# A change to a kernel

A Trainium2 kernel in Tile for eight cores. Each change is traced through the code before it is run; then its result is given, and at the end why.

## The inputs

From the reference program:

~~~python
kernel_name = 'mk_conv_preact_d2_conv_nchw256_r4_8675ad'
~~~

The reference program's inputs, by name, type and shape, before any split over the cores:

~~~text
x: bfloat16 [32, 64, 56, 56]
L0_conv_weight: bfloat16 [64, 64, 3, 3]
L0_conv_scale: bfloat16 [64]
L1_conv_v_reduce: bfloat16 [16, 64]
L1_conv_g_reduce: bfloat16 [16]
L1_conv_b_reduce: bfloat16 [16]
L1_conv_bn_gamma: bfloat16 [16]
L1_conv_bn_beta: bfloat16 [16]
L1_conv_bn_mean: bfloat16 [16]
L1_conv_bn_var: bfloat16 [16]
L1_conv_v_span: bfloat16 [784, 16]
L1_conv_g_span: bfloat16 [784]
L1_conv_b_span: bfloat16 [784]
~~~

## The kernel

This version passes the check below.

~~~python
import contextlib
import numpy as np
import ml_dtypes
from concourse import bass, mybir
from concourse.libnrt import PhysicalAddress, logical_to_physical_core_id, get_dma_mask_from_physical
BF = mybir.dt.bfloat16
F32 = mybir.dt.float32
AF = mybir.ActivationFunctionType
OP = mybir.AluOpType
E = mybir.EngineType
NP = 119
NQ = 117
NPC = 19
CHUNKS = [(0, 0, 1), (0, 1, 2), (0, 3, 3), (0, 6, 2), (1, 0, 3), (1, 3, 3), (1, 6, 1), (1, 7, 1)]
MAXR = 3
EPS = 1e-5
def input_shard_spec():
    return {"x": (("core_a", "core_b", "hbm"), None, None, None)}
def kernel(tc, ins, outs):
    nc = tc.nc
    out = outs[0]
    x = ins["x"]
    ident_d = nc.inline_tensor(np.eye(128, dtype=np.float32).astype(ml_dtypes.bfloat16), name="c_ident")
    pa = np.zeros((128, 128), np.float32)
    pb = np.zeros((128, 2, 128), np.float32)
    for i in range(128):
        for j in range(128):
            if i // 2 == j // 2:
                pa[i, j] = 0.5
            if (i % 64) // 2 == (j % 64) // 2:
                pb[i, j // 64, j] = 0.25
    pair_d = nc.inline_tensor(np.concatenate([pa, pb.reshape(128, 256)], axis=1), name="c_pair")
    e17 = np.zeros((17, NP), np.float32)
    mk = np.zeros((NP, 7), np.float32)
    for f in range(7):
        for j in range(17):
            e17[j, f * 17 + j] = 1.0
            mk[f * 17 + j, 6 - f] = 1.0
    e17_d = nc.inline_tensor(e17, name="c_e17")
    mk_d = nc.inline_tensor(mk, name="c_mask")
    Wp = nc.dram_tensor("wp_tab", [11, 16, 19 * 17], BF)
    Xd = [nc.dram_tensor(f"xpatch{P}", [3, 1241, 128], BF) for P in range(2)]
    recv = [nc.dram_tensor(f"recv{k}", [7, 128, 392 * n], BF) for k, (P, r0, n) in enumerate(CHUNKS)]
    with contextlib.ExitStack() as st:
        cpool = st.enter_context(tc.tile_pool(name="const", bufs=1))
        xpool = st.enter_context(tc.tile_pool(name="xp", bufs=1))
        wk = st.enter_context(tc.tile_pool(name="wk", bufs=2))
        xtp = st.enter_context(tc.tile_pool(name="xt", bufs=2))
        up = st.enter_context(tc.tile_pool(name="u", bufs=3))
        pu = st.enter_context(tc.psum_pool(name="pu", bufs=3))
        po = st.enter_context(tc.psum_pool(name="po", bufs=2))
        xin = [xpool.tile([128, 56, 56], BF, name=f"xin{P}") for P in range(2)]
        for P in range(2):
            for h in range(2):
                nc.sync.dma_start(out=xin[P][:, 28 * h:28 * h + 28, :].rearrange("p h w -> p (h w)"),
                                  in_=x[2 * P:2 * P + 2, :, 28 * h:28 * h + 28, :].rearrange("b c h w -> (b c) (h w)"))
        pair = cpool.tile([128, 384], F32, name="pair")
        nc.scalar.dma_start(out=pair[:, :128], in_=pair_d[:, :128])
        cw = cpool.tile([64, 64, 9], BF, name="cw")
        nc.scalar.dma_start(out=cw[:], in_=ins["L0_conv_weight"][:].rearrange("o i kh kw -> o i (kh kw)"))
        csc = cpool.tile([64, 1], BF, name="csc")
        nc.scalar.dma_start(out=csc[:], in_=ins["L0_conv_scale"][:].rearrange("(p o) -> p o", o=1))
        ident = cpool.tile([128, 128], BF, name="ident")
        nc.scalar.dma_start(out=ident[:], in_=ident_d[:])
        epst = cpool.tile([128, 2], F32, name="epst")
        nc.vector.memset(epst[:, 0:1], EPS)
        nc.scalar.activation(out=epst[:, 1:2], in_=epst[:, 0:1], func=AF.Sqrt)
        vs = cpool.tile([112, 7, 16], BF, name="vs")
        nc.sync.dma_start(out=vs[:], in_=ins["L1_conv_v_span"][:].rearrange("(ki q) j -> q ki j", ki=7))
        gs = cpool.tile([112, 7], BF, name="gs")
        nc.sync.dma_start(out=gs[:], in_=ins["L1_conv_g_span"][:].rearrange("(ki q) -> q ki", ki=7), allow_slow_non_contiguous=True)
        bs = cpool.tile([112, 7], BF, name="bs")
        nc.sync.dma_start(out=bs[:], in_=ins["L1_conv_b_span"][:].rearrange("(ki q) -> q ki", ki=7), allow_slow_non_contiguous=True)
        vr = cpool.tile([16, 64], BF, name="vr")
        nc.sync.dma_start(out=vr[:], in_=ins["L1_conv_v_reduce"][:])
        sm = cpool.tile([16, 6], BF, name="sm")
        for i, n in enumerate(("g_reduce", "b_reduce", "bn_gamma", "bn_beta", "bn_mean", "bn_var")):
            nc.sync.dma_start(out=sm[:, i:i + 1], in_=ins["L1_conv_" + n][:].rearrange("(p o) -> p o", o=1))
        e17t = cpool.tile([17, NP], F32, name="e17t")
        nc.sync.dma_start(out=e17t[:], in_=e17_d[:])
        mask = cpool.tile([NP, 7], F32, name="mask")
        nc.sync.dma_start(out=mask[:], in_=mk_d[:])
        nc.sync.dma_start(out=pair[:, 128:], in_=pair_d[:, 128:])
        xs = [[xpool.tile([128, 30, 58], BF, name=f"xs{P}{h}") for h in range(2)] for P in range(2)]
        x1n = [xpool.tile([128, 56, 60], BF, name=f"x1n{P}") for P in range(2)]
        x1 = [xpool.tile([128, 56, 56], BF, name=f"x1_{P}") for P in range(2)]
        for P in range(2):
            for h in range(2):
                nc.gpsimd.memset(xs[P][h][:, 29 * h:29 * h + 1, :], 0.0)
                nc.gpsimd.memset(xs[P][h][:, :, 0:58:57], 0.0)
        zt = cpool.tile([128, 384], BF, name="zt")
        nc.gpsimd.memset(zt[:], 0.0)
        for P in range(2):
            nc.gpsimd.memset(x1n[P][:, :, 56:60], 0.0)
        zv = zt[:].rearrange("p (w c) -> p w c", w=3)
        nc.gpsimd.dma_start(out=Wp[0:2].rearrange("k g f -> (k g) f"), in_=zt[:32, :323])
        nc.gpsimd.dma_start(out=Wp[9:11].rearrange("k g f -> (k g) f"), in_=zt[:32, :323])
        for P in range(2):
            nc.gpsimd.dma_start(out=Xd[P][:, 0:61, :].rearrange("w r c -> r w c"), in_=zv[:61])
            nc.gpsimd.dma_start(out=Xd[P][:, 1181:1241, :].rearrange("w r c -> r w c"), in_=zv[:60])
        sgw = cpool.tile([64, 9, 2, 64], BF, name="sgw")
        dsc = cpool.tile([64, 64], BF, name="dsc")
        wc = cpool.tile([128, 9, 64], BF, name="wc")
        def conv_weights():
            for h in range(2):
                nc.scalar.activation(out=sgw[:, :, h, :], in_=cw[:].rearrange("o i k -> o k i"), func=AF.Sign)
            nc.vector.tensor_tensor(out=dsc[:], in0=ident[:64, :64], in1=csc[:, 0:1].to_broadcast([64, 64]), op=OP.mult)
            ptw = pu.tile([128, 2, 512], F32, name="pu_t")
            for k in range(9):
                nc.tensor.matmul(ptw[:, k // 8, (k % 8) * 64:(k % 8) * 64 + 64], lhsT=sgw[:, k, :, :].rearrange("o h i -> o (h i)"),
                                 rhs=dsc[:], start=True, stop=True)
            nc.vector.tensor_copy(out=wc[:].rearrange("p k o -> p (k o)"), in_=ptw[:].rearrange("p a b -> p (a b)")[:, :576])
        R = {}
        load = [0.0, 0.0]
        sums = [cpool.tile([128, 2], F32, name=f"sums{P}") for P in range(2)]
        negm = [cpool.tile([128, 1], F32, name=f"negm{P}") for P in range(2)]
        def mean(P):
            for h in range(2):
                nc.vector.tensor_scalar(out=x1[P][:, 28 * h:28 * h + 28, :], in0=xin[P][:, 28 * h:28 * h + 28, :], scalar1=1.0, scalar2=0.0,
                                        op0=OP.mult, op1=OP.add, accum_out=sums[P][:, h:h + 1])
            pm = po.tile([128, 512], F32, name="po_t")
            for h in range(2):
                nc.tensor.matmul(pm[:, :1], lhsT=pair[:, 0:128], rhs=sums[P][:, h:h + 1], start=(h == 0), stop=(h == 1))
            nc.vector.tensor_scalar(out=negm[P][:], in0=pm[:, :1], scalar1=-1.0 / 3136.0, scalar2=None, op0=OP.mult)
        def sign(P, h):
            for (o0, o1, r0) in (((1, 29, 0), (29, 30, 28)) if h == 0 else ((0, 29, 27),)):
                nc.scalar.activation(out=xs[P][h][:, o0:o1, 1:57], in_=xin[P][:, r0:r0 + o1 - o0, :], func=AF.Sign,
                                     bias=negm[P][:, :1], scale=1.0)
        stats = {}
        def conv(P, c):
            if c == 0:
                stats[P] = wk.tile([128, 2, 4, 6], F32, name="stats")
            h, l0 = c // 2, 14 * (c % 2)
            pc = pu.tile([128, 2, 512], F32, name="pu_t")
            for k in range(10):
                for b in range(2):
                    for s_ in range(2):
                        if k < 9:
                            kh, kw = k // 3, k % 3
                            lhsT = wc[64 * b:64 * b + 64, k, :]
                            rhs = xs[P][h][64 * b:64 * b + 64, l0 + 7 * s_ + kh:l0 + 7 * s_ + kh + 7, kw:kw + 56]
                        else:
                            lhsT = ident[64 * b:64 * b + 64, 64 * b:64 * b + 64]
                            rhs = xin[P][64 * b:64 * b + 64, 14 * c + 7 * s_:14 * c + 7 * s_ + 7, :]
                        nc.tensor.matmul(pc[64 * s_:64 * s_ + 64, b, :392], lhsT=lhsT, rhs=rhs, start=(k == 0), stop=(k == 9))
                yield
            for b in range(2):
                for s_ in range(2):
                    nc.scalar.copy(out=x1[P][64 * b:64 * b + 64, 14 * c + 7 * s_:14 * c + 7 * s_ + 7, :].rearrange("p h w -> p (h w)"),
                                   in_=pc[64 * s_:64 * s_ + 64, b, :392])
                nc.vector.bn_stats(out=stats[P][:, b, c, :], in_=pc[:, b, :392])
        def normalize(P):
            mv = wk.tile([128, 2, 2], F32, name="mv")
            for b in range(2):
                nc.vector.bn_aggr(out=mv[:, b, :], in_=stats[P][:, b].rearrange("p a b -> p (a b)"))
            msq = wk.tile([128, 2], F32, name="msq")
            nc.vector.tensor_tensor(out=msq[:], in0=mv[:, :, 0], in1=mv[:, :, 0], op=OP.mult)
            nc.vector.tensor_tensor(out=mv[:, :, 1], in0=mv[:, :, 1], in1=msq[:], op=OP.add)
            yield
            pm = po.tile([128, 512], F32, name="po_t")
            for b in range(2):
                nc.tensor.matmul(pm[:, :2], lhsT=pair[:, 128 + 128 * b:256 + 128 * b], rhs=mv[:, b, :], start=(b == 0), stop=(b == 1))
            g = wk.tile([128, 5], F32, name="g5")
            nc.vector.tensor_copy(out=g[:, 0:2], in_=pm[:, :2])
            nc.vector.scalar_tensor_tensor(out=g[:, 2:3], in0=g[:, 0:1], scalar=g[:, 0:1], in1=g[:, 1:2], op0=OP.mult, op1=OP.subtract)
            yield
            nc.scalar.activation(out=g[:, 2:3], in_=g[:, 2:3], func=AF.Sqrt, scale=-1.0, bias=epst[:, 0:1])
            yield
            nc.vector.reciprocal(out=g[:, 3:4], in_=g[:, 2:3])
            nc.vector.scalar_tensor_tensor(out=g[:, 4:5], in0=g[:, 0:1], scalar=-1.0, in1=g[:, 3:4], op0=OP.mult, op1=OP.mult)
            for h in range(2):
                (nc.vector if P == 0 else nc.gpsimd).tensor_scalar(out=x1n[P][:, 28 * h:28 * h + 28, 0:56], in0=x1[P][:, 28 * h:28 * h + 28, :],
                                        scalar1=g[:, 3:4], scalar2=g[:, 4:5], op0=OP.mult, op1=OP.add)
            yield
        def transposes(P, h):
            xf = x1n[P][:].rearrange("p h w -> p (h w)")
            pt2 = pu.tile([128, 2, 8, 128], BF, name="pu_t")
            pt1 = po.tile([128, 8, 128], BF, name="po_t")
            xts = wk.tile([112, 3, 5, 128], BF, name="xts")
            for b in range(3):
                pt = pt2[:, b] if b < 2 else pt1[:]
                for k in range(5):
                    o = 1680 * h + 3 * k + b
                    nc.tensor.transpose(pt[:112, k, :], xf[:, o:min(o + 15 * 112, 3360):15], ident[:])
                src = pt[:112, :5, :].rearrange("p k c -> p (k c)")
                dst = xts[:, b].rearrange("p k c -> p (k c)")
                yield
                nc.vector.tensor_copy(out=dst, in_=src)
                load[1] += 400
                nc.sync.dma_start(out=Xd[P][b, 61 + 560 * h:621 + 560 * h, :].rearrange("(p k) c -> p (k c)", k=5), in_=dst)
        def rmaps(P):
            pr = pu.tile([128, 2, 512], F32, name="pu_t")
            xr = x1n[P][:].rearrange("p (r f) (a t) -> p f t r a", f=7, t=3)
            for tt in range(3):
                for f in range(7):
                    for b in range(2):
                        nc.tensor.matmul(pr[:NP, b, 152 * tt:152 * tt + 152].rearrange("p (r a) -> p r a", a=NPC),
                                         lhsT=WR[64 * b:64 * b + 64, 17 * f:17 * f + NP],
                                         rhs=xr[64 * b:64 * b + 64, f, 2 - tt, :, 0:NPC], start=(f == 0), stop=(f == 6),
                                         skip_group_check=True)
                    if f % 4 == 3:
                        yield
                yield
            r = wk.tile([NP, 2, 456], BF, name="r", bufs=1)
            nc.scalar.activation(out=r[:], in_=pr[:NP, :, :456], func=AF.Relu, bias=stv[:, 1:2], scale=stv[:, 0:1])
            R[P] = xpool.tile([NP, 7, 2, 3, 152], BF, name=f"R{P}")
            eng = nc.vector if P == 0 else nc.gpsimd
            load[0] += 811
            for n in range(7):
                eng.tensor_scalar(out=R[P][:, n].rearrange("p b t m -> p (b t m)"), in0=r[:].rearrange("p b m -> p (b m)"),
                                  scalar1=mask[:, n:n + 1], scalar2=None, op0=OP.mult)
        U = {}
        def load_xt(k):
            P, r0, nr = CHUNKS[k]
            xt = xtp.tile([NQ, MAXR, NPC, 128], BF, name="xt")
            s = Xd[P][0:1, 0, :]
            for rr in range(nr):
                for p in range(3):
                    srcap = bass.AP(tensor=s.tensor, offset=p * 1241 * 128 + 7 * (r0 + rr) * 20 * 128,
                                    ap=[[20 * 128, 13], [128, 3], [1, NPC * 128]])
                    nc.sync.dma_start(out=xt[39 * p:39 * p + 39, rr].rearrange("p n c -> p (n c)"), in_=srcap)
            return xt
        def ugen(k, tt, xt):
            nr = CHUNKS[k][2]
            u = up.tile([NP, MAXR * NPC, 128], BF, name="U")
            U[(k, tt)] = u
            m = nr * NPC * 2
            xv = xt[:, :nr].rearrange("p r n (b c) -> p (r n b) c", b=2)
            uv = u[:, :nr * NPC].rearrange("p n (b c) -> p (n b) c", b=2)
            for gp in range(8):
                ps = pu.tile([128, 2, 512], F32, name="pu_t")
                for gi in range(2):
                    g = 2 * gp + gi
                    nc.tensor.matmul(ps[:NP, gi, :4 * m].rearrange("p (n d) -> p n d", d=4), lhsT=T[:, tt, g, :],
                                     rhs=xv[:, :, 4 * g:4 * g + 4], start=True, stop=True)
                dst = uv[:, :, 8 * gp:8 * gp + 8].rearrange("p m (g d) -> p g m d", g=2)
                src = ps[:NP, :, :4 * m].rearrange("p g (m d) -> p g m d", d=4)
                ca, cd = 8 * m * 0.833 + 51, 8 * m * 1.04 + 65
                if load[0] + ca <= load[1] + cd:
                    nc.scalar.copy(out=dst, in_=src)
                    load[0] += ca
                else:
                    nc.vector.tensor_copy(out=dst, in_=src)
                    load[1] += cd
                yield
        def reduce(k, tt):
            P, r0, nr = CHUNKS[k]
            u = U.pop((k, tt))
            t = 2 - tt
            wn = NPC if 3 * (NPC - 1) + t < 56 else NPC - 1
            for rr in range(nr):
                ps = po.tile([128, 512], F32, name="po_t")
                for n in range(wn):
                    nc.tensor.matmul(ps[:, 14 * n:14 * n + 14].rearrange("p (b f) -> p b f", b=2), lhsT=u[:, rr * NPC + n, :],
                                     rhs=R[P][:, :, :, tt, (r0 + rr) * NPC + n].rearrange("p f b -> p b f"), start=True, stop=True,
                                     skip_group_check=True)
                    if n % 7 == 6:
                        yield
                for b in range(2):
                    src = ps[64 * b:64 * b + 64, :14 * wn].rearrange("p (w b f) -> p b f w", b=2, f=7)[:, b]
                    dst = x1[P][64 * b:64 * b + 64, 7 * (r0 + rr):7 * (r0 + rr) + 7, t:56:3]
                    nc.vector.tensor_tensor(out=dst, in0=src, in1=dst, op=OP.add)
                    load[1] += 133 * 1.04 + 65
                yield
        def drive(*gens, side=None):
            gens = [g for g in gens if g is not None]
            while gens:
                for g in list(gens):
                    try:
                        next(g)
                    except StopIteration:
                        gens.remove(g)
                if side is not None:
                    next(side, None)
        def steps(g, n):
            for _ in range(n):
                next(g, None)
        def reduce_weights():
            sq = cpool.tile([16, 64], F32, name="sq")
            ssr = cpool.tile([16, 1], F32, name="ssr")
            nc.vector.tensor_tensor(out=sq[:], in0=vr[:], in1=vr[:], op=OP.mult)
            nc.vector.tensor_reduce(out=ssr[:], in_=sq[:], axis=mybir.AxisListType.X, op=OP.add)
            nc.scalar.activation(out=ssr[:], in_=ssr[:], func=AF.Sqrt)
            nc.vector.reciprocal(out=ssr[:], in_=ssr[:])
            nc.vector.tensor_tensor(out=ssr[:], in0=ssr[:], in1=sm[:, 0:1], op=OP.mult)
            wrd = cpool.tile([16, 2, 64], BF, name="wrd")
            for h in range(2):
                nc.vector.tensor_scalar(out=wrd[:, h, :], in0=vr[:], scalar1=ssr[:, :1], scalar2=None, op0=OP.mult)
            pw = po.tile([128, 512], F32, name="po_t")
            nc.tensor.matmul(pw[:, :16], lhsT=wrd[:].rearrange("j h c -> j (h c)"), rhs=ident[:16, :16], start=True, stop=True)
            WR = cpool.tile([128, 221], BF, name="WR")
            nc.gpsimd.memset(WR[:], 0.0)
            nc.vector.tensor_copy(out=WR[:, 102:118], in_=pw[:, :16])
            st17 = cpool.tile([17, 2], F32, name="st17")
            nc.gpsimd.memset(st17[:, 0:1], 0.0)
            nc.gpsimd.memset(st17[:, 1:2], 1.0)
            tmp16 = cpool.tile([16, 2], F32, name="tmp16")
            nc.scalar.activation(out=tmp16[:, 0:1], in_=sm[:, 5:6], func=AF.Sqrt, bias=epst[:16, 0:1])
            nc.vector.reciprocal(out=tmp16[:, 0:1], in_=tmp16[:, 0:1])
            nc.vector.tensor_tensor(out=st17[:16, 0:1], in0=tmp16[:, 0:1], in1=sm[:, 2:3], op=OP.mult)
            nc.vector.tensor_tensor(out=tmp16[:, 1:2], in0=sm[:, 1:2], in1=sm[:, 4:5], op=OP.subtract)
            nc.vector.tensor_tensor(out=tmp16[:, 1:2], in0=tmp16[:, 1:2], in1=st17[:16, 0:1], op=OP.mult)
            nc.vector.tensor_tensor(out=st17[:16, 1:2], in0=tmp16[:, 1:2], in1=sm[:, 3:4], op=OP.add)
            pst = po.tile([128, 512], F32, name="po_t")
            nc.tensor.matmul(pst[:NP, :2], lhsT=e17t[:], rhs=st17[:], start=True, stop=True)
            stv = cpool.tile([NP, 2], F32, name="stv")
            nc.vector.tensor_copy(out=stv[:], in_=pst[:NP, :2])
            return WR, stv
        def span_weights():
            sqs = cpool.tile([112, 7, 16], F32, name="sqs")
            ss = cpool.tile([112, 7], F32, name="ss")
            nc.vector.tensor_tensor(out=sqs[:], in0=vs[:], in1=vs[:], op=OP.mult)
            nc.vector.tensor_reduce(out=ss[:], in_=sqs[:], axis=mybir.AxisListType.X, op=OP.add)
            nc.scalar.activation(out=ss[:], in_=ss[:], func=AF.Sqrt)
            nc.vector.reciprocal(out=ss[:], in_=ss[:])
            nc.vector.tensor_tensor(out=ss[:], in0=ss[:], in1=gs[:], op=OP.mult)
            Wt = cpool.tile([112, 19, 17], BF, name="Wt")
            nc.gpsimd.memset(Wt[:], 0.0)
            nc.vector.tensor_tensor(out=Wt[:, 6:13, 0:16], in0=vs[:], in1=ss[:].unsqueeze(2).to_broadcast([112, 7, 16]), op=OP.mult)
            nc.vector.tensor_copy(out=Wt[:, 6:13, 16], in_=bs[:])
            nc.sync.dma_start(out=Wp[2:9].rearrange("k g f -> (k g) f"), in_=Wt[:].rearrange("p e j -> p (e j)"))
            T = cpool.tile([NQ, 3, 16, NP], BF, name="T")
            for qw in range(9):
                a, p = qw // 3, qw % 3
                src = Wp[0:1, :, 0:NP]
                srcap = bass.AP(tensor=src.tensor, offset=qw * 16 * 323, ap=[[17, 13], [323, 48], [1, NP]])
                nc.sync.dma_start(out=T[39 * p + a:39 * p + 39:3, :, :, :].rearrange("q t g f -> q (t g) f"), in_=srcap)
            return T
        ms = tc.manual_schedule(engines={E.PE, E.Activation, E.DVE, E.SP})
        ms.__enter__()
        mean(0)
        conv_weights()
        sign(0, 0)
        mean(1)
        sign(0, 1)
        sign(1, 0)
        T = span_weights()
        drive(conv(0, 0))
        sign(1, 1)
        drive(conv(0, 1))
        WR, stv = reduce_weights()
        drive(conv(0, 2))
        drive(conv(0, 3))
        cv = [conv(1, c) for c in range(4)]
        nm = normalize(0)
        next(nm)
        steps(cv[0], 5)
        next(nm)
        next(nm)
        steps(cv[0], 4)
        drive(nm)
        tr = transposes(0, 0)
        drive(tr)
        drive(cv[0])
        drive(transposes(0, 1))
        xts_ = {0: load_xt(0)}
        drive(cv[1])
        drive(rmaps(0))
        xts_[1] = load_xt(1)
        drive(cv[2])
        drive(cv[3])
        def side():
            yield from normalize(1)
            for _ in range(24):
                yield
            for h in range(2):
                yield from transposes(1, h)
            yield from rmaps(1)
        sd = side()
        with tc.collective(replica_groups=[list(range(8))], shared_outs=[r_[:] for r_ in recv], sems=len(CHUNKS)) as cc:
            def send(k):
                P, r0, nr = CHUNKS[k]
                src = x1[P][:, 7 * r0:7 * (r0 + nr), :].rearrange("p h w -> p (h w)")
                for arm in tc.SwitchCoreId([E.Pool, E.SP], n=256):
                    rank = arm.logical % 8
                    base = arm.logical - rank
                    dst_p = logical_to_physical_core_id(base, arm.node_id_4)
                    pa_ = PhysicalAddress.from_phys(dst_p, node_id=arm.node_id_4)
                    if rank == 0:
                        if k == 0:
                            cc.wait_entry_barrier(synchronizes=[r_[:] for r_ in recv])
                        nc.sync.dma_start(out=out[2 * P:2 * P + 2, :, 7 * r0:7 * (r0 + nr), :].rearrange("b c h w -> (b c) (h w)"), in_=src)
                        inc = 0
                        for r in range(1, 8):
                            sp = logical_to_physical_core_id(base + r, arm.node_id_4)
                            inc += bin(get_dma_mask_from_physical(sp, dst_p)).count("1")
                        for j in ([k - 1] if k else []) + ([k] if k == len(CHUNKS) - 1 else []):
                            Pj, rj, nj = CHUNKS[j]
                            cc.wait_inc(cc.sems[j], inc, acquire=[recv[j][:]])
                            dstap = bass.AP(tensor=out[0:1, 0:1, 0:1, 0:1].tensor, offset=(4 + 2 * Pj) * 64 * 3136 + 7 * rj * 56,
                                            ap=[[3136, 128], [4 * 64 * 3136, 7], [1, 392 * nj]])
                            nc.sync.dma_start(out=dstap, in_=recv[j][:].rearrange("r p f -> p r f"))
                    else:
                        cc.remote_dma(recv[k][rank - 1], src, remote_sem=cc.sems[k], pid=pa_.pnc, routing_id=pa_.rid,
                                      dma_engine_mask=get_dma_mask_from_physical(int(arm) % 128, dst_p))
            prev = None
            for k in range(len(CHUNKS)):
                if k + 1 < len(CHUNKS) and k + 1 not in xts_:
                    xts_[k + 1] = load_xt(k + 1)
                for tt in range(3):
                    drive(ugen(k, tt, xts_[k]), reduce(*prev) if prev else None, side=sd)
                    if prev and prev[1] == 2:
                        send(prev[0])
                    prev = (k, tt)
            drive(reduce(*prev))
            send(prev[0])
        ms.__exit__(None, None, None)
~~~

## The check

Each version is built for the chip and then run in the instruction-level simulator with its race detector on. The run must end, and the outputs must be finite and agree with the reference within bounds. A version can fail by a data race, a semaphore race, a deadlock, NaN or inf, wrong values, a read of memory that it has not written, or a refusal by the build. The simulator fills memory that was never written with NaN and refuses most reads of bytes that still belong to an earlier tile. Tile gives a tile its slot at its first write; tiles of one tag take their slots in the order in which the code first writes them, while other ready work may be reordered; a deadlock over slots is found when the kernel is built.

## Change 1, to the kernel above

~~~diff
--- before.py
+++ after.py
@@ -47,25 +47,39 @@
         wk = st.enter_context(tc.tile_pool(name="wk", bufs=2))
         xtp = st.enter_context(tc.tile_pool(name="xt", bufs=2))
         up = st.enter_context(tc.tile_pool(name="u", bufs=3))
-        pu = st.enter_context(tc.psum_pool(name="pu", bufs=3))
-        po = st.enter_context(tc.psum_pool(name="po", bufs=2))
+        ps8 = st.enter_context(tc.psum_pool(name="ps8", bufs=1))
+        rot = [0, 0, 0]
+        def banks2():
+            j = rot[0] % 3
+            rot[0] += 1
+            return ps8.tile([128, 2, 512], F32, name=f"pair{j}", offset=4096 * j)
+        def bank_of6(dt=F32):
+            j = rot[1] % 6
+            rot[1] += 1
+            return ps8.tile([128, 2048 // mybir.dt.size(dt)], dt, name=f"one{j}_{mybir.dt.size(dt)}", offset=2048 * j)
+        def bank_small():
+            j = 6 + rot[2] % 2
+            rot[2] += 1
+            return ps8.tile([128, 512], F32, name=f"small{j}", offset=2048 * j)
         xin = [xpool.tile([128, 56, 56], BF, name=f"xin{P}") for P in range(2)]
-        for P in range(2):
+        def load_x(P):
             for h in range(2):
                 nc.sync.dma_start(out=xin[P][:, 28 * h:28 * h + 28, :].rearrange("p h w -> p (h w)"),
                                   in_=x[2 * P:2 * P + 2, :, 28 * h:28 * h + 28, :].rearrange("b c h w -> (b c) (h w)"))
-        pair = cpool.tile([128, 384], F32, name="pair")
-        nc.scalar.dma_start(out=pair[:, :128], in_=pair_d[:, :128])
-        cw = cpool.tile([64, 64, 9], BF, name="cw")
-        nc.scalar.dma_start(out=cw[:], in_=ins["L0_conv_weight"][:].rearrange("o i kh kw -> o i (kh kw)"))
+        load_x(0)
         csc = cpool.tile([64, 1], BF, name="csc")
         nc.scalar.dma_start(out=csc[:], in_=ins["L0_conv_scale"][:].rearrange("(p o) -> p o", o=1))
         ident = cpool.tile([128, 128], BF, name="ident")
         nc.scalar.dma_start(out=ident[:], in_=ident_d[:])
+        cw = cpool.tile([64, 64, 9], BF, name="cw")
+        nc.scalar.dma_start(out=cw[:], in_=ins["L0_conv_weight"][:].rearrange("o i kh kw -> o i (kh kw)"))
+        pair = cpool.tile([128, 384], F32, name="pair")
+        nc.scalar.dma_start(out=pair[:, :128], in_=pair_d[:, :128])
         epst = cpool.tile([128, 2], F32, name="epst")
         nc.vector.memset(epst[:, 0:1], EPS)
         nc.scalar.activation(out=epst[:, 1:2], in_=epst[:, 0:1], func=AF.Sqrt)
         vs = cpool.tile([112, 7, 16], BF, name="vs")
+        load_x(1)
         nc.sync.dma_start(out=vs[:], in_=ins["L1_conv_v_span"][:].rearrange("(ki q) j -> q ki j", ki=7))
         gs = cpool.tile([112, 7], BF, name="gs")
         nc.sync.dma_start(out=gs[:], in_=ins["L1_conv_g_span"][:].rearrange("(ki q) -> q ki", ki=7), allow_slow_non_contiguous=True)
@@ -82,7 +96,8 @@
         nc.sync.dma_start(out=mask[:], in_=mk_d[:])
         nc.sync.dma_start(out=pair[:, 128:], in_=pair_d[:, 128:])
         xs = [[xpool.tile([128, 30, 58], BF, name=f"xs{P}{h}") for h in range(2)] for P in range(2)]
-        x1n = [xpool.tile([128, 56, 60], BF, name=f"x1n{P}") for P in range(2)]
+        x1f = [xpool.tile([128, 3600], BF, name=f"x1n{P}") for P in range(2)]
+        x1n = [t[:, :3360].rearrange("p (h w) -> p h w", w=60) for t in x1f]
         x1 = [xpool.tile([128, 56, 56], BF, name=f"x1_{P}") for P in range(2)]
         for P in range(2):
             for h in range(2):
@@ -92,6 +107,7 @@
         nc.gpsimd.memset(zt[:], 0.0)
         for P in range(2):
             nc.gpsimd.memset(x1n[P][:, :, 56:60], 0.0)
+            nc.gpsimd.memset(x1f[P][:, 3360:], 0.0)
         zv = zt[:].rearrange("p (w c) -> p w c", w=3)
         nc.gpsimd.dma_start(out=Wp[0:2].rearrange("k g f -> (k g) f"), in_=zt[:32, :323])
         nc.gpsimd.dma_start(out=Wp[9:11].rearrange("k g f -> (k g) f"), in_=zt[:32, :323])
@@ -101,11 +117,12 @@
         sgw = cpool.tile([64, 9, 2, 64], BF, name="sgw")
         dsc = cpool.tile([64, 64], BF, name="dsc")
         wc = cpool.tile([128, 9, 64], BF, name="wc")
-        def conv_weights():
+        def conv_weights_a():
             for h in range(2):
                 nc.scalar.activation(out=sgw[:, :, h, :], in_=cw[:].rearrange("o i k -> o k i"), func=AF.Sign)
             nc.vector.tensor_tensor(out=dsc[:], in0=ident[:64, :64], in1=csc[:, 0:1].to_broadcast([64, 64]), op=OP.mult)
-            ptw = pu.tile([128, 2, 512], F32, name="pu_t")
+        def conv_weights_b():
+            ptw = banks2()
             for k in range(9):
                 nc.tensor.matmul(ptw[:, k // 8, (k % 8) * 64:(k % 8) * 64 + 64], lhsT=sgw[:, k, :, :].rearrange("o h i -> o (h i)"),
                                  rhs=dsc[:], start=True, stop=True)
@@ -118,7 +135,8 @@
             for h in range(2):
                 nc.vector.tensor_scalar(out=x1[P][:, 28 * h:28 * h + 28, :], in0=xin[P][:, 28 * h:28 * h + 28, :], scalar1=1.0, scalar2=0.0,
                                         op0=OP.mult, op1=OP.add, accum_out=sums[P][:, h:h + 1])
-            pm = po.tile([128, 512], F32, name="po_t")
+        def mean_pair(P):
+            pm = bank_small()
             for h in range(2):
                 nc.tensor.matmul(pm[:, :1], lhsT=pair[:, 0:128], rhs=sums[P][:, h:h + 1], start=(h == 0), stop=(h == 1))
             nc.vector.tensor_scalar(out=negm[P][:], in0=pm[:, :1], scalar1=-1.0 / 3136.0, scalar2=None, op0=OP.mult)
@@ -131,7 +149,7 @@
             if c == 0:
                 stats[P] = wk.tile([128, 2, 4, 6], F32, name="stats")
             h, l0 = c // 2, 14 * (c % 2)
-            pc = pu.tile([128, 2, 512], F32, name="pu_t")
+            pc = [bank_of6() for _ in range(2)]
             for k in range(10):
                 for b in range(2):
                     for s_ in range(2):
@@ -142,13 +160,17 @@
                         else:
                             lhsT = ident[64 * b:64 * b + 64, 64 * b:64 * b + 64]
                             rhs = xin[P][64 * b:64 * b + 64, 14 * c + 7 * s_:14 * c + 7 * s_ + 7, :]
-                        nc.tensor.matmul(pc[64 * s_:64 * s_ + 64, b, :392], lhsT=lhsT, rhs=rhs, start=(k == 0), stop=(k == 9))
+                        nc.tensor.matmul(pc[b][64 * s_:64 * s_ + 64, :392], lhsT=lhsT, rhs=rhs, start=(k == 0), stop=(k == 9))
                 yield
             for b in range(2):
                 for s_ in range(2):
-                    nc.scalar.copy(out=x1[P][64 * b:64 * b + 64, 14 * c + 7 * s_:14 * c + 7 * s_ + 7, :].rearrange("p h w -> p (h w)"),
-                                   in_=pc[64 * s_:64 * s_ + 64, b, :392])
-                nc.vector.bn_stats(out=stats[P][:, b, c, :], in_=pc[:, b, :392])
+                    dst = x1[P][64 * b:64 * b + 64, 14 * c + 7 * s_:14 * c + 7 * s_ + 7, :].rearrange("p h w -> p (h w)")
+                    src = pc[b][64 * s_:64 * s_ + 64, :392]
+                    if b == 1 and s_ == 1:
+                        nc.vector.tensor_copy(out=dst, in_=src)
+                    else:
+                        nc.scalar.copy(out=dst, in_=src)
+                nc.vector.bn_stats(out=stats[P][:, b, c, :], in_=pc[b][:, :392])
         def normalize(P):
             mv = wk.tile([128, 2, 2], F32, name="mv")
             for b in range(2):
@@ -157,7 +179,7 @@
             nc.vector.tensor_tensor(out=msq[:], in0=mv[:, :, 0], in1=mv[:, :, 0], op=OP.mult)
             nc.vector.tensor_tensor(out=mv[:, :, 1], in0=mv[:, :, 1], in1=msq[:], op=OP.add)
             yield
-            pm = po.tile([128, 512], F32, name="po_t")
+            pm = bank_small()
             for b in range(2):
                 nc.tensor.matmul(pm[:, :2], lhsT=pair[:, 128 + 128 * b:256 + 128 * b], rhs=mv[:, b, :], start=(b == 0), stop=(b == 1))
             g = wk.tile([128, 5], F32, name="g5")
@@ -173,15 +195,12 @@
                                         scalar1=g[:, 3:4], scalar2=g[:, 4:5], op0=OP.mult, op1=OP.add)
             yield
         def transposes(P, h):
-            xf = x1n[P][:].rearrange("p h w -> p (h w)")
-            pt2 = pu.tile([128, 2, 8, 128], BF, name="pu_t")
-            pt1 = po.tile([128, 8, 128], BF, name="po_t")
             xts = wk.tile([112, 3, 5, 128], BF, name="xts")
             for b in range(3):
-                pt = pt2[:, b] if b < 2 else pt1[:]
+                pt = bank_of6(BF)[:].rearrange("p (k c) -> p k c", c=128)
                 for k in range(5):
                     o = 1680 * h + 3 * k + b
-                    nc.tensor.transpose(pt[:112, k, :], xf[:, o:min(o + 15 * 112, 3360):15], ident[:])
+                    nc.tensor.transpose(pt[:, k, :], x1f[P][:, o:o + 15 * 127 + 1:15], ident[:])
                 src = pt[:112, :5, :].rearrange("p k c -> p (k c)")
                 dst = xts[:, b].rearrange("p k c -> p (k c)")
                 yield
@@ -189,20 +208,21 @@
                 load[1] += 400
                 nc.sync.dma_start(out=Xd[P][b, 61 + 560 * h:621 + 560 * h, :].rearrange("(p k) c -> p (k c)", k=5), in_=dst)
         def rmaps(P):
-            pr = pu.tile([128, 2, 512], F32, name="pu_t")
-            xr = x1n[P][:].rearrange("p (r f) (a t) -> p f t r a", f=7, t=3)
+            pr = [bank_of6() for _ in range(2)]
+            xr = x1n[P].rearrange("p (r f) (a t) -> p f t r a", f=7, t=3)
             for tt in range(3):
                 for f in range(7):
                     for b in range(2):
-                        nc.tensor.matmul(pr[:NP, b, 152 * tt:152 * tt + 152].rearrange("p (r a) -> p r a", a=NPC),
-                                         lhsT=WR[64 * b:64 * b + 64, 17 * f:17 * f + NP],
+                        nc.tensor.matmul(pr[b][:, 152 * tt:152 * tt + 152].rearrange("p (r a) -> p r a", a=NPC),
+                                         lhsT=WR[64 * b:64 * b + 64, 17 * f:17 * f + 128],
                                          rhs=xr[64 * b:64 * b + 64, f, 2 - tt, :, 0:NPC], start=(f == 0), stop=(f == 6),
                                          skip_group_check=True)
                     if f % 4 == 3:
                         yield
                 yield
             r = wk.tile([NP, 2, 456], BF, name="r", bufs=1)
-            nc.scalar.activation(out=r[:], in_=pr[:NP, :, :456], func=AF.Relu, bias=stv[:, 1:2], scale=stv[:, 0:1])
+            for b in range(2):
+                nc.scalar.activation(out=r[:, b], in_=pr[b][:NP, :456], func=AF.Relu, bias=stv[:, 1:2], scale=stv[:, 0:1])
             R[P] = xpool.tile([NP, 7, 2, 3, 152], BF, name=f"R{P}")
             eng = nc.vector if P == 0 else nc.gpsimd
             load[0] += 811
@@ -228,10 +248,10 @@
             xv = xt[:, :nr].rearrange("p r n (b c) -> p (r n b) c", b=2)
             uv = u[:, :nr * NPC].rearrange("p n (b c) -> p (n b) c", b=2)
             for gp in range(8):
-                ps = pu.tile([128, 2, 512], F32, name="pu_t")
+                ps = banks2()
                 for gi in range(2):
                     g = 2 * gp + gi
-                    nc.tensor.matmul(ps[:NP, gi, :4 * m].rearrange("p (n d) -> p n d", d=4), lhsT=T[:, tt, g, :],
+                    nc.tensor.matmul(ps[:, gi, :4 * m].rearrange("p (n d) -> p n d", d=4), lhsT=T[:, tt, g, :],
                                      rhs=xv[:, :, 4 * g:4 * g + 4], start=True, stop=True)
                 dst = uv[:, :, 8 * gp:8 * gp + 8].rearrange("p m (g d) -> p g m d", g=2)
                 src = ps[:NP, :, :4 * m].rearrange("p g (m d) -> p g m d", d=4)
@@ -249,7 +269,7 @@
             t = 2 - tt
             wn = NPC if 3 * (NPC - 1) + t < 56 else NPC - 1
             for rr in range(nr):
-                ps = po.tile([128, 512], F32, name="po_t")
+                ps = bank_small()
                 for n in range(wn):
                     nc.tensor.matmul(ps[:, 14 * n:14 * n + 14].rearrange("p (b f) -> p b f", b=2), lhsT=u[:, rr * NPC + n, :],
                                      rhs=R[P][:, :, :, tt, (r0 + rr) * NPC + n].rearrange("p f b -> p b f"), start=True, stop=True,
@@ -275,71 +295,75 @@
         def steps(g, n):
             for _ in range(n):
                 next(g, None)
-        def reduce_weights():
-            sq = cpool.tile([16, 64], F32, name="sq")
-            ssr = cpool.tile([16, 1], F32, name="ssr")
+        sq = cpool.tile([16, 64], F32, name="sq")
+        ssr = cpool.tile([16, 1], F32, name="ssr")
+        sqs = cpool.tile([112, 7, 16], F32, name="sqs")
+        ss = cpool.tile([112, 7], F32, name="ss")
+        tmp16 = cpool.tile([16, 2], F32, name="tmp16")
+        st17 = cpool.tile([17, 2], F32, name="st17")
+        nc.gpsimd.memset(st17[:, 0:1], 0.0)
+        nc.gpsimd.memset(st17[:, 1:2], 1.0)
+        wrd = cpool.tile([16, 2, 64], BF, name="wrd")
+        WR = cpool.tile([128, 230], BF, name="WR")
+        nc.gpsimd.memset(WR[:], 0.0)
+        stv = cpool.tile([NP, 2], F32, name="stv")
+        Wt = cpool.tile([112, 19, 17], BF, name="Wt")
+        nc.gpsimd.memset(Wt[:], 0.0)
+        T = cpool.tile([NQ, 3, 16, 128], BF, name="T")
+        nc.gpsimd.memset(T[:, :, :, NP:], 0.0)
+        def weights_a():
+            nc.vector.tensor_tensor(out=sqs[:], in0=vs[:], in1=vs[:], op=OP.mult)
+            nc.vector.tensor_reduce(out=ss[:], in_=sqs[:], axis=mybir.AxisListType.X, op=OP.add)
             nc.vector.tensor_tensor(out=sq[:], in0=vr[:], in1=vr[:], op=OP.mult)
             nc.vector.tensor_reduce(out=ssr[:], in_=sq[:], axis=mybir.AxisListType.X, op=OP.add)
+            nc.scalar.activation(out=ss[:], in_=ss[:], func=AF.Sqrt)
             nc.scalar.activation(out=ssr[:], in_=ssr[:], func=AF.Sqrt)
+            nc.scalar.activation(out=tmp16[:, 0:1], in_=sm[:, 5:6], func=AF.Sqrt, bias=epst[:16, 0:1])
+        def weights_b():
+            nc.vector.reciprocal(out=ss[:], in_=ss[:])
+            nc.vector.tensor_tensor(out=ss[:], in0=ss[:], in1=gs[:], op=OP.mult)
+            nc.vector.tensor_tensor(out=Wt[:, 6:13, 0:16], in0=vs[:], in1=ss[:].unsqueeze(2).to_broadcast([112, 7, 16]), op=OP.mult)
+            nc.vector.tensor_copy(out=Wt[:, 6:13, 16], in_=bs[:])
+            nc.sync.dma_start(out=Wp[2:9].rearrange("k g f -> (k g) f"), in_=Wt[:].rearrange("p e j -> p (e j)"))
+            for qw in range(9):
+                a, p = qw // 3, qw % 3
+                src = Wp[0:1, :, 0:NP]
+                srcap = bass.AP(tensor=src.tensor, offset=qw * 16 * 323, ap=[[17, 13], [323, 48], [1, NP]])
+                nc.sync.dma_start(out=T[39 * p + a:39 * p + 39:3, :, :, :NP].rearrange("q t g f -> q (t g) f"), in_=srcap)
             nc.vector.reciprocal(out=ssr[:], in_=ssr[:])
             nc.vector.tensor_tensor(out=ssr[:], in0=ssr[:], in1=sm[:, 0:1], op=OP.mult)
-            wrd = cpool.tile([16, 2, 64], BF, name="wrd")
             for h in range(2):
                 nc.vector.tensor_scalar(out=wrd[:, h, :], in0=vr[:], scalar1=ssr[:, :1], scalar2=None, op0=OP.mult)
-            pw = po.tile([128, 512], F32, name="po_t")
-            nc.tensor.matmul(pw[:, :16], lhsT=wrd[:].rearrange("j h c -> j (h c)"), rhs=ident[:16, :16], start=True, stop=True)
-            WR = cpool.tile([128, 221], BF, name="WR")
-            nc.gpsimd.memset(WR[:], 0.0)
-            nc.vector.tensor_copy(out=WR[:, 102:118], in_=pw[:, :16])
-            st17 = cpool.tile([17, 2], F32, name="st17")
-            nc.gpsimd.memset(st17[:, 0:1], 0.0)
-            nc.gpsimd.memset(st17[:, 1:2], 1.0)
-            tmp16 = cpool.tile([16, 2], F32, name="tmp16")
-            nc.scalar.activation(out=tmp16[:, 0:1], in_=sm[:, 5:6], func=AF.Sqrt, bias=epst[:16, 0:1])
             nc.vector.reciprocal(out=tmp16[:, 0:1], in_=tmp16[:, 0:1])
             nc.vector.tensor_tensor(out=st17[:16, 0:1], in0=tmp16[:, 0:1], in1=sm[:, 2:3], op=OP.mult)
             nc.vector.tensor_tensor(out=tmp16[:, 1:2], in0=sm[:, 1:2], in1=sm[:, 4:5], op=OP.subtract)
             nc.vector.tensor_tensor(out=tmp16[:, 1:2], in0=tmp16[:, 1:2], in1=st17[:16, 0:1], op=OP.mult)
             nc.vector.tensor_tensor(out=st17[:16, 1:2], in0=tmp16[:, 1:2], in1=sm[:, 3:4], op=OP.add)
-            pst = po.tile([128, 512], F32, name="po_t")
+        def weights_c():
+            pw = bank_small()
+            nc.tensor.matmul(pw[:, :16], lhsT=wrd[:].rearrange("j h c -> j (h c)"), rhs=ident[:16, :16], start=True, stop=True)
+            nc.vector.tensor_copy(out=WR[:, 102:118], in_=pw[:, :16])
+            pst = bank_small()
             nc.tensor.matmul(pst[:NP, :2], lhsT=e17t[:], rhs=st17[:], start=True, stop=True)
-            stv = cpool.tile([NP, 2], F32, name="stv")
             nc.vector.tensor_copy(out=stv[:], in_=pst[:NP, :2])
-            return WR, stv
-        def span_weights():
-            sqs = cpool.tile([112, 7, 16], F32, name="sqs")
-            ss = cpool.tile([112, 7], F32, name="ss")
-            nc.vector.tensor_tensor(out=sqs[:], in0=vs[:], in1=vs[:], op=OP.mult)
-            nc.vector.tensor_reduce(out=ss[:], in_=sqs[:], axis=mybir.AxisListType.X, op=OP.add)
-            nc.scalar.activation(out=ss[:], in_=ss[:], func=AF.Sqrt)
-            nc.vector.reciprocal(out=ss[:], in_=ss[:])
-            nc.vector.tensor_tensor(out=ss[:], in0=ss[:], in1=gs[:], op=OP.mult)
-            Wt = cpool.tile([112, 19, 17], BF, name="Wt")
-            nc.gpsimd.memset(Wt[:], 0.0)
-            nc.vector.tensor_tensor(out=Wt[:, 6:13, 0:16], in0=vs[:], in1=ss[:].unsqueeze(2).to_broadcast([112, 7, 16]), op=OP.mult)
-            nc.vector.tensor_copy(out=Wt[:, 6:13, 16], in_=bs[:])
-            nc.sync.dma_start(out=Wp[2:9].rearrange("k g f -> (k g) f"), in_=Wt[:].rearrange("p e j -> p (e j)"))
-            T = cpool.tile([NQ, 3, 16, NP], BF, name="T")
-            for qw in range(9):
-                a, p = qw // 3, qw % 3
-                src = Wp[0:1, :, 0:NP]
-                srcap = bass.AP(tensor=src.tensor, offset=qw * 16 * 323, ap=[[17, 13], [323, 48], [1, NP]])
-                nc.sync.dma_start(out=T[39 * p + a:39 * p + 39:3, :, :, :].rearrange("q t g f -> q (t g) f"), in_=srcap)
-            return T
         ms = tc.manual_schedule(engines={E.PE, E.Activation, E.DVE, E.SP})
         ms.__enter__()
         mean(0)
-        conv_weights()
+        conv_weights_a()
+        mean_pair(0)
+        conv_weights_b()
         sign(0, 0)
+        sign(0, 1)
         mean(1)
-        sign(0, 1)
+        weights_a()
+        drive(conv(0, 0))
+        mean_pair(1)
+        weights_b()
         sign(1, 0)
-        T = span_weights()
-        drive(conv(0, 0))
+        drive(conv(0, 1))
         sign(1, 1)
-        drive(conv(0, 1))
-        WR, stv = reduce_weights()
         drive(conv(0, 2))
+        weights_c()
         drive(conv(0, 3))
         cv = [conv(1, c) for c in range(4)]
         nm = normalize(0)
@@ -349,8 +373,7 @@
         next(nm)
         steps(cv[0], 4)
         drive(nm)
-        tr = transposes(0, 0)
-        drive(tr)
+        drive(transposes(0, 0))
         drive(cv[0])
         drive(transposes(0, 1))
         xts_ = {0: load_xt(0)}
~~~

### Trace

1. Hunks in order.
 - Pools `pu` (3 x 2 banks) and `po` (2 banks) become one pool `ps8`, `bufs=1`. It holds tiles at fixed offsets: `pair0..2` on banks 0-1, 2-3, 4-5; `one0..5` on banks 0..5; `small6`, `small7` on banks 6, 7. The counters are `rot[0..2]`.
 - The input loads are reordered (`load_x`).
 - `x1n` becomes a view of `x1f` [128, 3600], with a tail memset.
 - `conv_weights` and `mean` are split.
 - `conv`, `rmaps` and `transposes` take single banks from `bank_of6`. `ugen` takes `banks2`. `reduce`, `normalize` and the small matmuls take `bank_small`.
 - The transposes, `rmaps` and `ugen` matmuls are widened to 128 columns. `WR` grows to 230 and `T` to 128.
 - The weight functions are regrouped as `weights_a/b/c`. The opening order changes.
 - `side()`, `drive`, `send` and the chunk loop are untouched.

2. Shapes. In `x1f[P][:, o:o + 15 * 127 + 1:15]` the largest `o` is 1680+12+2 = 1694. The last element read is 1694+1905 = 3599, inside 3600. Elements 3360..3599 are written by `memset(x1f[P][:, 3360:], 0.0)`, and columns 56:60 of each row by the other memset. Only `pt[:112, :5]` is read out afterwards. The widened transposes read written bytes.

3. `WR[..., 17 * f:17 * f + 128]` at f=6 ends at 102+128 = 230, the tile's width. The memset covers all of it. `T[:, :, :, NP:]` is zeroed and the nine DMAs fill `:NP`: p = 0..2 and a = 0..2 give partitions 39p+a in steps of 3, 13 rows each, so all 117. Results on partitions 119..127 are never read, since `src = ps[:NP, ...]`. These hold.

4. Moved reads. `sign(0, 0)` needs `negm[0]`, which `mean_pair(0)` writes before it. `sign(1, 0)` follows `mean_pair(1)`. `conv(0, 0)` needs `wc` from `conv_weights_b` and both signs. `WR` and `stv` are first used in `rmaps(0)`, after `weights_c`. `T` is first used in `ugen`, after `weights_b`. Each has its writer first.

5. Does `conv` mix groups in a quadrant? Bank `pc[b]` has the s_ halves on partitions 0-63 and 64-127, so quadrants 0-1 and 2-3. The Trainium skill's PSUM page says that a start clears the written bits per bank and quadrant, so the two groups are independent. In `rmaps`, though, three tt groups share a bank. They run one after another on separate columns, and an earlier finished group only loses its bits, not its data.

6. Which banks does the early part take? `rot[1]`: conv(0,0) 0,1; conv(0,1) 2,3; conv(0,2) 4,5; conv(0,3) 0,1; cv[0] 2,3; transposes(0,0) 4,5,0 while cv[0] still holds 2,3; transposes(0,1) 1,2,3; cv[1] 4,5; rmaps(0) 0,1; cv[2] 2,3; cv[3] 4,5. No live bank is asked for again here: by transposes(0,0), conv(0,3) has had its readers issued. `rot[1]` ends at 24. `rot[0]` is 1 after `ptw`.

7. The question for the chunk loop: `ugen` and `side` now draw from the same banks 0..5 with separate counters, and `transposes` and `rmaps` keep a tile across a `yield`. Can `banks2` hand out a bank that the side generator still holds?
 Side calls: `normalize(1)` has 4 yields, calls 1-4. Waits are calls 5-28. transposes(1,0) begins at call 29, transposes(1,1) at 32, and rmaps(1) at 35, after the last copy of the transposes.
 Rounds: each `ugen` has 8 yields, so 9 rounds, and `side` is called in every round. The `reduce` of chunk 0 has 3 yields (n=6, n=13, end of row). So chunk 0 takes calls 1-27. Drive (k=1, tt=0) takes calls 28-36, and (1,1) starts at 37.

8. Banks in drive (1,0): 24 `ugen` tiles have passed, so its first tile is `pair(25 % 3) = pair1`, then pair2, pair0, pair1, ...
 Round 2 (call 29): after `ugen` used pair2, side runs `pt = bank_of6(BF)` with `rot[1]` = 24, so bank 0. PE transposes into it, then `yield`.
 Round 3: `ugen` takes `pair0`, banks 0-1, and issues its matmuls, before side's call 30 issues `nc.vector.tensor_copy(out=dst, in_=src)` out of bank 0.
 The new tile overlaps one whose only reader is later in the code.

9. What orders them? If the pool protects the bytes, PE's pair0 matmul waits for that VectorE copy. Between them in round 3, `reduce(0, 2)` issues matmuls n=14..18 and its two VectorE adds. `manual_schedule` names PE and DVE; its name implies code order on both, though its code is not printed. Then PE is held at pair0, the reduce matmuls are behind it, the adds wait for them, and the pt copy is behind the adds. That is a closed cycle, whichever engine takes `ugen`'s own copy.

10. Could another order save round 3, for instance VectorE taking the copy early? Check `rmaps(1)`. Call 35 is round 8: `pr` takes `rot[1]` 30 and 31, banks 0 and 1, and writes f=0..3 of tt=0. Call 36 writes f=4..6. Then drive (1,1) round 1: u=32 gives `pair(33 % 3) = pair0`, banks 0-1, whose PE matmuls are issued before call 37 writes tt=1. `pr` is released only after `nc.scalar.activation(out=r[:, b], in_=pr[b][:NP, :456], ...)` at call 41. That needs tt=1 and tt=2 matmuls, which sit behind pair0's matmul on PE. PE waits for its own later instructions. MATMULs start and complete in program order on TensorE, so the hardware does not get round this.

11. If instead the offset placement were not protected, pair0's matmuls would overwrite bank 0 before the `pt` copy. That would give a stale read or wrong values. The printed lines do not show which, but neither gives a correct run. The old `pu` pool had three slots: `pr` held one, and `ugen` could turn over in the other two. Merging onto fixed offsets removed that freedom.

12. Remaining places. `bank_small`: `reduce` holds small6 or small7 over yields, and `normalize(1)` takes one with its copy issued before its next yield, in calls 1-4. No `reduce` runs during calls 1-9. `pw` and `pst` take the two in turn. These close.

13. Weighing: shapes, initial writes and the opening order hold. The overlap between `pair` tiles and side's `one` tiles is met first at drive (1,0) round 3 and again, unavoidably in code order, with `rmaps(1)`. The forecast is a slot cycle on PE and VectorE, found at build. Silent overwriting is the less likely form.

Verdict before the run: it deadlocks (chance of passing: 4 in 100).

### Result

The version deadlocked.

~~~text
concourse.bass_interp.DeadlockException: Deadlock detected!
Tile pair0_992 (needed by I-993, InstMatmult from kernel.py::254) is waiting for a slot of tag 'offset=0 bytes=4096 bufs=1 align_bytes=32' of pool 'ps8' (bufs=1); live tiles on the bytes of that tag's free slots: one0_2_986.
If tiles on the same bytes must be live at the same time, give one of them other bytes, for example with offset= or a larger ring window.
Core 0, ins I-994, InstMatmult from kernel.py::254 deadlocked waiting for instruction I-993, InstMatmult from kernel.py::254 to start in instruction I-994
Core 0, ins I-995, InstTensorCopy from kernel.py::260 deadlocked waiting for instruction I-993, InstMatmult from kernel.py::254 to complete in instruction I-995
Core 0, ins I-995, InstTensorCopy from kernel.py::260 deadlocked waiting for instruction I-994, InstMatmult from kernel.py::254 to complete in instruction I-995
Core 0, ins I-996, InstMatmult from kernel.py::274 deadlocked waiting for instruction I-994, InstMatmult from kernel.py::254 to start in instruction I-996
Core 0, ins I-997, InstMatmult from kernel.py::274 deadlocked waiting for instruction I-996, InstMatmult from kernel.py::274 to start in instruction I-997
Core 0, ins I-998, InstMatmult from kernel.py::274 deadlocked waiting for instruction I-997, InstMatmult from kernel.py::274 to start in instruction I-998
Core 0, ins I-999, InstMatmult from kernel.py::274 deadlocked waiting for instruction I-996, InstMatmult from concourse/kernel
~~~

## Trying a fix

Steps 8 to 10 found this: `pair0_992`, first written by I-993, waits for `one0_2_986`, the bf16 transpose tile whose copy comes later. `rmaps(1)` repeats the slip with `pr`. `banks2` must skip pairs that `side` holds across a `yield`. The message's last line is cut.

~~~diff
--- before.py
+++ after.py
@@ -50,5 +50,8 @@
         ps8 = st.enter_context(tc.psum_pool(name="ps8", bufs=1))
         rot = [0, 0, 0]
+        held = []
         def banks2():
+            while rot[0] % 3 in held:
+                rot[0] += 1
             j = rot[0] % 3
             rot[0] += 1
@@ -198,4 +201,5 @@
             xts = wk.tile([112, 3, 5, 128], BF, name="xts")
             for b in range(3):
+                held.append(rot[1] % 6 // 2)
                 pt = bank_of6(BF)[:].rearrange("p (k c) -> p k c", c=128)
                 for k in range(5):
@@ -206,7 +210,9 @@
                 yield
                 nc.vector.tensor_copy(out=dst, in_=src)
+                held.clear()
                 load[1] += 400
                 nc.sync.dma_start(out=Xd[P][b, 61 + 560 * h:621 + 560 * h, :].rearrange("(p k) c -> p (k c)", k=5), in_=dst)
         def rmaps(P):
+            held.extend([rot[1] % 6 // 2, (rot[1] + 1) % 6 // 2])
             pr = [bank_of6() for _ in range(2)]
             xr = x1n[P].rearrange("p (r f) (a t) -> p f t r a", f=7, t=3)
@@ -226,4 +232,5 @@
             R[P] = xpool.tile([NP, 7, 2, 3, 152], BF, name=f"R{P}")
             eng = nc.vector if P == 0 else nc.gpsimd
+            held.clear()
             load[0] += 811
             for n in range(7):
~~~

Each transpose holds one pair until its copy is issued. `rmaps(1)` takes counts 30 and 31, banks 0 and 1, so it holds only `pair0` until both activations. `ugen` keeps two pairs and issues each copy before it yields, so side never meets an unread pair tile. PSUM stays at eight banks. The loop in `banks2` ends, since at most one pair is held there. A hidden fault beyond drive (1,0) is the remaining risk, and it weighs little. Chance of passing: 88 in 100.

The patched version passed the check.

The run confirms the cure in the simulator; the patched version was not run on a chip. It gives up one of `ugen`'s three pairs of banks at a time between calls 29 and 41 of `side`. No run tested the `rmaps` lines alone. `conv` keeps `pc` across yields without an entry in `held`, which is harmless only because no `banks2` call comes meanwhile.

## Why change 1 failed

The rule that decides is that a tile waits for the last use of an earlier tile on its bytes. If that use can run only after work that stands behind the waiting tile's first write on an in-order engine, the wait cannot end. The message states the first half, and `manual_schedule` supplies the order.

The passing kernel had three `pu` slots not tied to fixed banks. `pt2` or `pr` held one while `ugen` cycled through the others.

On a chip. The build stops while the instructions are being ordered, so no program exists and nothing reaches a chip.

The trace in hindsight. The forecast was right, by the right cause. Steps 7 to 9 decided it: call 29, bank 0, pair0 in round 3. The recount agrees.

Step 4 is false in "`conv(0, 0)` needs `wc` from `conv_weights_b` and both signs". With c=0, h is 0, so it reads `xs[0][0]`, which `sign(0, 0)` fills inside its zeroed border; `sign(0, 1)` writes `xs[0][1]`.

Step 9 rested on the unprinted `manual_schedule`. The wait of I-996 for the start of I-994 bears out the order on PE; the printed part of the message ends before the VectorE adds. I-995, from line 260, is the `nc.scalar.copy` of `ugen`, so it is not part of the VectorE queue; step 9 did not depend on that copy's engine. The result settles step 11: the bytes are protected, not overwritten.

The `rmaps(1)` cycle of step 10 was not run to. The patched version keeps the inner yields of `rmaps` and lets `banks2` skip `pair0` while `pr` is held, so its pass does not show that cycle by itself.

To carry over. When separate rotating allocators are laid over the same PSUM bytes at fixed offsets, make each one account for what the other holds through interleaved generators. Where a tile held across a `yield` overlaps one requested before the held tile's last reader is issued, check that this reader depends, by data or by engine order, on nothing behind the new tile's first write.
